# A change to a kernel

A Trainium2 kernel in Tile. Each change is traced through the code before it is run; then its result is given, and at the end why.

## The inputs

The reference program's inputs, by name, type and shape:

~~~text
x: float32 [2, 64, 256, 256]
L0_conv_img: float32 [2, 3, 512, 512]
L0_conv_w_pos: float32 [32, 64]
L0_conv_w_img: float32 [32, 3]
L0_conv_w_comp: float32 [64]
L1_conv_p1_in_w: float32 [256, 64]
L1_conv_p1_conv_w: float32 [128, 1, 4]
L1_conv_p1_conv_b: float32 [128]
L1_conv_p1_xproj_w: float32 [36, 128]
L1_conv_p1_dt_w: float32 [128, 4]
L1_conv_p1_dt_b: float32 [128]
L1_conv_p1_Alog: float32 [128, 16]
L1_conv_p1_D: float32 [128]
L1_conv_p1_out_w: float32 [64, 128]
L1_conv_p2_in_w: float32 [256, 64]
L1_conv_p2_conv_w: float32 [128, 1, 4]
L1_conv_p2_conv_b: float32 [128]
L1_conv_p2_xproj_w: float32 [36, 128]
L1_conv_p2_dt_w: float32 [128, 4]
L1_conv_p2_dt_b: float32 [128]
L1_conv_p2_Alog: float32 [128, 16]
L1_conv_p2_D: float32 [128]
L1_conv_p2_out_w: float32 [64, 128]
L1_conv_ln1_g: float32 [64]
L1_conv_ln1_b: float32 [64]
L1_conv_ln2_g: float32 [64]
L1_conv_ln2_b: float32 [64]
L2_conv_w_in: float32 [384, 64]
L2_conv_w_dw: float32 [384, 1, 3, 3]
L2_conv_fft_filter: float32 [384, 1, 1, 8, 5]
L2_conv_w_out: float32 [64, 192]
L3_conv_q_table: float32 [8, 8]
~~~

## The kernel

This version passes the check below. Parts that the changes do not touch are left out, as marked.

~~~python
import math
from contextlib import ExitStack
import numpy as np
import concourse.bass as bass
import concourse.tile as tile
from concourse import mybir
from concourse._compat import with_exitstack
F32 = mybir.dt.float32
BF16 = mybir.dt.bfloat16
AF = mybir.ActivationFunctionType
ALU = mybir.AluOpType
PSUM = bass.MemoryType.PSUM
DRAM = bass.MemoryType.DRAM
P = 128
C = 64
H = W = 256
HW = H * W
SUB = 512
NSUB = HW // SUB
DS = 16
RND = 1.5 * 2.0**23
def _resize_matrix(n_in, n_out):
    scale = n_in / n_out
    r = np.zeros((n_out, n_in))
    for o in range(n_out):
        w = np.maximum(0.0, 1.0 - np.abs(np.arange(n_in) - ((o + 0.5) * scale - 0.5)) / scale)
        r[o] = w / w.sum()
    return r
def _positions(n, d):
    div = np.exp(np.arange(0, d, 2, dtype=np.float32) * np.float32(-math.log(10000.0) / d))
    a = np.arange(n, dtype=np.float32)[None, :] * div[:, None]
    return np.stack([np.sin(a), np.cos(a)], axis=1).reshape(d, n)
def _fourier():
    basis, pick = [], []
    i, j = np.meshgrid(np.arange(8), np.arange(8), indexing="ij")
    for k2 in range(5):
        for k1 in range(8):
            edge = k2 in (0, 4)
            if edge and k1 > 4:
                continue
            angle = 2 * np.pi * ((k1 * i + k2 * j) % 8) / 8
            s = np.zeros((8, 5))
            if edge and k1 in (0, 4):
                s[k1, k2] = 1.0
                basis.append(np.cos(angle) / 8)
# ... lines 46 to 55 left out
def _dct():
    i, k = np.arange(8), np.arange(8)[:, None]
    d = np.cos(np.pi * (2 * i + 1) * k / 16) * np.where(k == 0, math.sqrt(1 / 8), math.sqrt(2 / 8))
    d = d.astype(np.float32).astype(np.float64)
    return np.einsum("ij,lk->iljk", d, d).reshape(64, 64)
def _two_patches(t, image_rows):
    m = np.zeros((2, 8, 8, 2, 8, 8))
    for p in range(2):
        m[p, :, :, p] = t.reshape(8, 8, 8, 8)
    m = m.transpose(0, 1, 2, 4, 3, 5)
    if image_rows:
        m = m.transpose(1, 0, 2, 3, 4, 5)
    return m.reshape(128, 128)
# ... lines 69 to 92 left out
class Kernel:
    def __init__(self, ctx, tc, a, out):
        self.tc, self.nc, self.a, self.out = tc, tc.nc, a, out
        self.const = ctx.enter_context(tc.tile_pool(name="const", bufs=1))
        self.dram = ctx.enter_context(tc.tile_pool(name="dram", bufs=1, space=DRAM))
        self.ident = self.load("c_ident")
        self.pair = self.load("c_pair")
        self.block = self.load("c_block")
    def load(self, name, pool=None):
        ap = self.a[name]
        t = (pool or self.const).tile(list(ap.shape), F32, name=f"t_{name}", tag=f"t_{name}")
        self.nc.sync.dma_start(t, ap)
        return t
    def load2(self, name, pool):
        ap = self.a[name]
        t = pool.tile([P, ap.shape[1]], F32, name=f"t_{name}", tag=f"t_{name}")
        for b in range(2):
            self.nc.sync.dma_start(t[b * C : (b + 1) * C], ap)
        return t
    def scratch(self, name, shape=(P, HW)):
        return self.dram.tile(list(shape), F32, name=name, tag=name)
    def new_stats(self, name):
        return self.const.tile([P, 132, 6], F32, name=name, tag="stats", bufs=2)
    def group_norm(self, name, stats, n):
        nc = self.nc
        with self.tc.tile_pool(name=f"gn_{name}", bufs=1) as pool, self.tc.tile_pool(
            name=f"gnp_{name}", bufs=1, space=PSUM
        ) as psum:
            mv = pool.tile([P, 2], F32, name="mv")
            nc.vector.bn_aggr(mv, stats[:, :n, :].rearrange("p n s -> p (n s)"))
            ps = psum.tile([P, 2], F32, name="gnps")
            nc.tensor.matmul(ps, self.pair, mv, start=True, stop=True)
            mg = pool.tile([P, 2], F32, name="mg")
            nc.vector.tensor_copy(mg, ps)
            d = pool.tile([P, 1], F32, name="d")
            nc.vector.tensor_sub(d, mv[:, 0:1], mg[:, 0:1])
            d2 = pool.tile([P, 1], F32, name="d2")
            nc.vector.tensor_mul(d2, d, d)
            ps2 = psum.tile([P, 1], F32, name="gnps2")
            nc.tensor.matmul(ps2, self.pair, d2, start=True, stop=True)
            var = pool.tile([P, 1], F32, name="var")
            nc.vector.scalar_tensor_tensor(var, mg[:, 1:2], 1e-5, ps2, ALU.add, ALU.add)
            half = pool.tile([P, 1], F32, name="half")
            nc.gpsimd.memset(half, -0.5)
            scale = self.const.tile([P, 1], F32, name=f"gns_{name}", tag=f"gns_{name}")
            nc.gpsimd.tensor_tensor(scale, var, half, ALU.pow)
            shift = self.const.tile([P, 1], F32, name=f"gnb_{name}", tag=f"gnb_{name}")
            nc.vector.scalar_tensor_tensor(shift, mg[:, 0:1], -1.0, scale, ALU.mult, ALU.mult)
        return scale, shift
    def affine_patches(self, pool, name, in_, coeffs, **kw):
        t = pool.tile([P, W // 16, P], F32, name=name, **kw)
        self.affine(
            t.rearrange("p g (i c) -> p i g c", c=16),
            in_.rearrange("p i (g c) -> p i g c", c=16),
            coeffs,
        )
        return t
    def affine(self, out, in_, coeffs):
        self.nc.scalar.activation(out, in_, AF.Identity, scale=coeffs[0], bias=coeffs[1])
    def input_stats(self, x):
# ... lines 153 to 155 left out
        with self.tc.tile_pool(name="in", bufs=3) as pool:
            for i in range(HW // n):
                t = pool.tile([P, n], F32, name="xin")
# ... lines 159 to 164 left out
    def resize(self, rimg):
        nc, a = self.nc, self.a
        with self.tc.tile_pool(name="rs", bufs=2) as pool, self.tc.tile_pool(
            name="rsp", bufs=2, space=PSUM
        ) as psum:
            rt = pool.tile([P, 4, 256], F32, name="rt", bufs=1)
            nc.sync.dma_start(rt, a["c_resize"].rearrange("(k p) n -> p k n", p=P))
            for i in range(6):
                src = pool.tile([P, 4, 512], F32, name="src")
                nc.sync.dma_start(src, a["img"][i].rearrange("(k p) w -> p k w", p=P))
                mid = pool.tile([P, 4, 256], F32, name="mid")
                for wt in range(4):
                    ps = psum.tile([P, 256], F32, name="rps")
# ... lines 178 to 182 left out
                dst = pool.tile([P, 2, 256], F32, name="dst")
                for ht in range(2):
                    ps = psum.tile([P, 256], F32, name="rps")
# ... lines 186 to 191 left out
    def layer0(self, x, y, coeffs):
        nc, tc, a = self.nc, self.tc, self.a
        R = 8
# ... lines 195 to 201 left out
        with ExitStack() as ctx:
            keep = ctx.enter_context(tc.tile_pool(name="l0k", bufs=1))
            pool = ctx.enter_context(tc.tile_pool(name="l0", bufs=2))
            pos = self.load("c_pos", keep)
            wc = self.load2("w_comp", keep)
            wcomp = keep.tile([P, P], F32, name="wcomp")
            nc.vector.tensor_scalar(wcomp, self.block, wc, None, ALU.mult)
            w_e = keep.tile([38, P], F32, name="w_e")
            w_y = keep.tile([32, P], F32, name="w_y")
# ... lines 211 to 216 left out
            by_row = keep.tile([P, H], F32, name="by_row")
            with tc.tile_pool(name="l0pr", bufs=1, space=PSUM) as psum:
                ps = psum.tile([P, H], F32, name="rowps")
                nc.tensor.matmul(ps, w_y, pos, start=True, stop=True)
                nc.vector.tensor_copy(by_row, ps)
            rts = [keep.tile([38, R, W], F32, name=f"rt{i}", tag=f"rt{i}") for i in range(2)]
            for t in rts:
                nc.vector.tensor_copy(t[0:32], pos.unsqueeze(1).to_broadcast([32, R, W]))
            gs = [keep.tile([P, R + 6, W + 4], F32, name=f"g{i}", tag=f"g{i}") for i in range(2)]
            es = [keep.tile([P, R + 6, W + 4], F32, name=f"e{i}", tag=f"e{i}") for i in range(2)]
            moved = {
                n: [
                    keep.tile([P, 2, W + 4], F32, name=f"mv{n}{i}", tag=f"mv{n}{i}")
# ... lines 230 to 236 left out
            p_l = ctx.enter_context(tc.tile_pool(name="l0pl", bufs=1, space=PSUM))
            p_e = ctx.enter_context(tc.tile_pool(name="l0pe", bufs=1, space=PSUM))
            p_f = ctx.enter_context(tc.tile_pool(name="l0pf", bufs=4, space=PSUM))
            p_s = ctx.enter_context(tc.tile_pool(name="l0ps", bufs=1, space=PSUM))
            p_o = ctx.enter_context(tc.tile_pool(name="l0po", bufs=1, space=PSUM))
            xt, fea, sq, pr, term = {}, {}, {}, {}, {}
            inner = slice(2, 2 + W)
            def load(k):
                if 0 <= k < nblk:
                    xt[k] = pool.tile([P, R, W], F32, name="xt", bufs=3)
                    nc.sync.dma_start(xt[k], xv[:, R * k : R * k + R])
                    nc.sync.dma_start(rts[k % 2][32:38], rv[:, R * k : R * k + R])
            def features(n):
                k, s = divmod(n, per)
                fea[n] = pool.tile([P, 2, W], F32, name="fea")
                self.affine(fea[n], xt[k][:, 2 * s : 2 * s + 2], coeffs)
            def embed(n):
                k, s = divmod(n, per)
                g, e = gs[k % 2], es[k % 2]
                rows = slice(4 + 2 * s, 6 + 2 * s)
                if s == 0 and k:
                    for t in (gs, es):
                        nc.scalar.copy(t[k % 2][:, 2:4], t[1 - k % 2][:, R + 2 : R + 4])
                pl = p_l.tile([P, 2, W], F32, name="pl")
                nc.tensor.matmul(pl, wcomp, fea[n], start=True, stop=True)
                pe = p_e.tile([P, 2, W], F32, name="pe")
                nc.tensor.matmul(
                    pe, w_e, rts[k % 2][:, 2 * s : 2 * s + 2], start=True, stop=True
                )
                sg = pool.tile([P, 2, W], F32, name="sg")
                nc.scalar.activation(sg, pl, AF.Sigmoid)
                for i in range(2):
                    r = 2 * n + i
                    nc.scalar.activation(
                        e[:, 4 + 2 * s + i, inner],
                        pe[:, i],
                        AF.Identity,
                        bias=by_row[:, r : r + 1],
# ... lines 275 to 278 left out
            def at(n):
                k, s = divmod(n, per)
                if s == per - 1 and k + 1 < nblk:
                    return gs[(k + 1) % 2], es[(k + 1) % 2], 2
                return gs[k % 2], es[k % 2], 4 + 2 * s
            def near(t, j, name):
                dy, dx = shift[name]
                return t[:, j + dy : j + dy + 2, 2 + dx : 2 + dx + W]
            def products(n):
                _, e, j = at(n)
                own = e[:, j : j + 2, inner]
                sq[n] = pool.tile([P, 2, W], F32, name="sq")
                nc.scalar.activation(sq[n], own, AF.Square)
                for name in "ABCD":
                    t = pool.tile([P, 2, W], F32, name="pr", bufs=8)
                    nc.gpsimd.tensor_tensor(t, own, near(e, j, name), ALU.mult)
                    pr[n, name] = t
            def score(t):
                pf = p_f.tile([P, 2, W], F32, name="pf")
                nc.tensor.matmul(pf, self.block, t, start=True, stop=True)
                return pf
            def mult(n, name, in_, pf):
                t = pool.tile([P, 2, W], F32, name="term", bufs=10)
                nc.vector.tensor_tensor(t, in_, pf, ALU.mult)
                term[n, name] = t
            def move(n, name, own, pf):
                t = moved[name][n % len(moved[name])]
                nc.vector.tensor_tensor(t[:, :, inner], own, pf, ALU.mult)
            def moved_to(n, name):
                dy, dx = shift[name]
                n -= dy // 2
                return moved[name][n % len(moved[name])][:, :, 2 - dx : 2 - dx + W]
            def add(eng, n, name, other):
                t = term[n, name]
                eng.tensor_add(t, t, other)
            load(0)
            load(1)
            E = mybir.EngineType
            with tc.manual_schedule(engines={E.PE, E.DVE, E.Activation, E.Pool, E.SP}):
                features(0)
                for t in range(nstep + 5):
                    if t and t % per == 0:
                        load(t // per + 1)
                    gated = embed(t) if t < nstep else None
# ... lines 323 to 326 left out
                    if 0 <= last < nstep:
                        acc = p_o.tile([P, 2, W], F32, name="acc")
# ... lines 329 to 331 left out
                    def out(name):
                        if acc is not None:
                            nc.tensor.matmul(
                                acc,
                                self.ident,
                                term.pop((last, name)),
                                start=name == "A",
                                stop=name == "D",
                            )
# ... lines 341 to 344 left out
                    if 0 <= n < nstep:
# ... lines 346 to 348 left out
                        part = p_s.tile([P, 2, W], F32, name="part")
# ... lines 350 to 365 left out
                    if acc is not None:
                        k, s = divmod(last, per)
                        yt = pool.tile([P, 2, W], F32, name="yt")
# ... lines 369 to 372 left out
    def load_turned(self, name, pool):
        ap = self.a[name]
        t = pool.tile(list(ap.shape), F32, name=f"t_{name}", tag=f"t_{name}")
        for i in range(4):
            self.nc.sync.dma_start(t[i::4], ap[32 * i : 32 * i + 32])
        return t
    def mamba_weights(self, m, keep):
        nc, a = self.nc, self.a
        w = {}
        with self.tc.tile_pool(name=f"mw{m}", bufs=1) as pool, self.tc.tile_pool(
            name=f"mwp{m}", bufs=1, space=PSUM
        ) as psum:
            def kept(name, shape, dt=F32):
                return keep.tile(shape, dt, name=f"{m}{name}", tag=f"{m}{name}")
# ... lines 387 to 389 left out
            taps = pool.tile([P, 4, P], F32, name=f"{m}taps")
            nc.sync.dma_start(taps, a[f"{m}conv_wT"].partition_broadcast(P))
            w["conv"] = kept("conv", [P, 4, P])
            def turned(t):
                return t.rearrange("p (i d) -> p d i", i=4)
            def straight(t):
                return t.rearrange("p (d i) -> p d i", i=4)
# ... lines 397 to 402 left out
            dt_in_t = pool.tile([4, P], F32, name=f"{m}dt_in")
            nc.vector.tensor_copy(straight(dt_in_t), turned(dt_in))
            ps = psum.tile([P, P], F32, name=f"{m}ps")
# ... lines 406 to 417 left out
            alog = pool.tile([P, 4, 4], F32, name=f"{m}alog")
# ... lines 419 to 423 left out
            ea = pool.tile([P, 4, 4], F32, name=f"{m}ea")
# ... lines 425 to 432 left out
            mo = pool.tile([P, 1], F32, name=f"{m}mo")
# ... lines 434 to 438 left out
    def softplus(self, out, in_, bias):
        self.nc.scalar.activation(out, in_, AF.Softplus, bias=bias)
    def layer1(self, x, y, coeffs):
        nc, tc, a = self.nc, self.tc, self.a
        T = SUB
        nch = HW // T
        stats = self.new_stats("stats_1")
        with ExitStack() as ctx:
            keep = ctx.enter_context(tc.tile_pool(name="l1k", bufs=1))
            ws = [self.mamba_weights(m, keep) for m in ("p1_", "p2_")]
            mean = keep.tile([P, P], F32, name="mean")
# ... lines 450 to 453 left out
            eps = keep.tile([P, 1], F32, name="eps")
            nc.vector.memset(eps, 1e-5)
            io = ctx.enter_context(tc.tile_pool(name="l1io", bufs=3))
            wide = ctx.enter_context(tc.tile_pool(name="l1w", bufs=3))
            pool = ctx.enter_context(tc.tile_pool(name="l1", bufs=2))
            states = ctx.enter_context(tc.tile_pool(name="l1s", bufs=2))
            spill = ctx.enter_context(tc.tile_pool(name="l1d", bufs=3, space=DRAM))
            p_mm = ctx.enter_context(tc.tile_pool(name="l1pm", bufs=3, space=PSUM))
            p_a = ctx.enter_context(tc.tile_pool(name="l1pa", bufs=3, space=PSUM))
            p_b = ctx.enter_context(tc.tile_pool(name="l1pb", bufs=1, space=PSUM))
            p_y = ctx.enter_context(tc.tile_pool(name="l1py", bufs=1, space=PSUM))
            state = {}
            for m in range(2):
                for b in range(2):
                    st = states.tile([P, 4, 4], F32, name=f"st{m}{b}", tag=f"st{m}{b}")
                    nc.vector.memset(st, 0.0)
                    state[m, b] = st
            def mm(out, lhsT, rhs, start=True, stop=True):
                nc.tensor.matmul(out, lhsT, rhs, start=start, stop=stop)
            xs, raw, last = {}, {}, [None, None]
            def padded(m, i):
                t = io.tile([P, T + 3], F32, name=f"xin{m}", tag=f"xin{m}")
                if i == 0:
                    nc.gpsimd.memset(t[:, 0:3], 0.0)
                else:
                    nc.scalar.copy(t[:, 0:3], last[m][:, T : T + 3])
                last[m] = xs[m, i] = t
                return t
            def load(i):
                if i < nch:
                    raw[i] = io.tile([P, T], F32, name="x1t", bufs=2)
                    nc.sync.dma_start(raw[i], x[:, i * T : (i + 1) * T])
            def front(m, i, t):
# ... lines 487 to 493 left out
                pv = [p_mm.tile([P, T], F32, name="mm") for _ in range(2)]
# ... lines 495 to 499 left out
                pr = [p_mm.tile([P, T], F32, name="mm")]
                mm(pr[0], w["res"][halves[0]], xin[halves[0], 3 : 3 + T])
                yield
                pr.append(p_a.tile([P, T], F32, name="da"))
                mm(pr[1], w["res"][halves[1]], xin[halves[1], 3 : 3 + T])
                u = pool.tile([P, 2, T], F32, name="u", bufs=3)
# ... lines 506 to 508 left out
                for b in range(2):
                    r = pool.tile([P, T], F32, name="res", bufs=8)
# ... lines 511 to 513 left out
                pd = [p_mm.tile([P, T], F32, name="mm") for _ in range(2)]
                for b in range(2):
                    mm(pd[b], w["dt"], u[:, b])
                pb = p_mm.tile([64, T], F32, name="mm")
# ... lines 518 to 520 left out
                delta = pool.tile([P, 2, T], F32, name="delta", bufs=1)
# ... lines 522 to 524 left out
                bc = pool.tile([64, T], F32, name="bc", bufs=3)
                nc.scalar.copy(bc, pb)
                du = pool.tile([P, 2, T], F32, name="du", bufs=1)
# ... lines 528 to 530 left out
                d_bc = spill.tile([2, 32, T], F32, name="d_bc")
                nc.sync.dma_start(d_bc.rearrange("b n t -> (b n) t"), bc)
                d_dl = spill.tile([2, P, T], F32, name="d_dl")
                nc.sync.dma_start(d_dl.rearrange("b c t -> c b t"), delta)
                yield
                d_dv = spill.tile([2, P, T], F32, name="d_dv")
# ... lines 537 to 539 left out
            def fetch(t, b):
                d_bc, d_dl, d_dv = t["spilt"]
                quads = [slice(32 * q, 32 * q + 32) for q in range(4)]
                for name, src in ("dl", d_dl), ("dv", d_dv):
                    s = t[name, b] = wide.tile([P, 4, T], F32, name=name)
                    for q in quads:
                        nc.sync.dma_start(s[q], src[b].rearrange("(d i) t -> d i t", i=4))
                c = t["cb", b] = wide.tile([P, 5, T], F32, name="cb")
# ... lines 548 to 554 left out
            def gate(t, b):
                r = t["res"][b]
                nc.vector.tensor_tensor(r, r, t.pop("py"), ALU.mult)
            def gate_first(t):
                r = t["res"][0]
                own_py = pool.tile([P, T], F32, name="own_py", bufs=1)
                nc.scalar.copy(own_py, t.pop("py"))
                nc.gpsimd.tensor_tensor(r, r, own_py, ALU.mult)
            def layer_norm(m, i, t):
                po = p_mm.tile([P, T], F32, name="mm")
# ... lines 565 to 567 left out
                sq = pool.tile([P, T], F32, name="lsq", bufs=1)
                nc.scalar.activation(sq, po, AF.Square)
                if m == 1:
                    own = io.tile([P, T], F32, name="x1r", bufs=1)
                    nc.sync.dma_start(own, x[:, i * T : (i + 1) * T])
                pq = p_mm.tile([P, T], F32, name="mm")
                mm(pq, mean, sq)
                own_po = pool.tile([P, T], F32, name="lpo", bufs=1)
# ... lines 576 to 582 left out
                out = padded(1, i)[:, 3:] if m == 0 else io.tile([P, T], F32, name="x2t", bufs=1)
# ... lines 584 to 593 left out
            FRONT = {(0, 1), (0, 3), (1, 3), (2, 3), (3, 3), (4, 3), (5, 1), (5, 3), (6, 0)}
            NORM, LATER = {(4, 4), (5, 3), (6, 3), (7, 1)}, {(0, 2), (2, 1)}
            def aside(n):
# ... lines 597 to 600 left out
                def d(b):
                    t["py"] = p_y.tile([P, T], F32, name="py")
                    mm(t["py"], ws[tasks[n][0]]["d"], t["u"][:, b], True, False)
                def at(g, k):
                    if (g, k) in LATER and n > 1:
                        next(ts[n - 1]["norm"], None)
                    if (g, k) == (6, 3):
                        gate_first(t)
                    if n and (g, k) in NORM:
                        next(t["norm"])
                    if (g, k) in FRONT:
                        next(ahead, None)
                    if g in (2, 6) and k == 3:
                        d(g // 4)
                    if g in (1, 5) and k == 3 and n + 1 < len(tasks):
                        fetch(ts[n + 1], g // 4)
                return at
# ... lines 618 to 621 left out
            E = mybir.EngineType
            with tc.manual_schedule(engines={E.PE, E.DVE, E.Activation, E.Pool, E.SP}):
# ... lines 624 to 628 left out
                def spread():
                    n, b, j = next(rows, (None, None, None))
                    if n is None:
                        return None
                    pb = p_b.tile([P, T], F32, name="pb")
                    rows_b = slice(32 * b, 32 * b + 32)
                    mm(pb, sel[rows_b, j], ts[n]["bc"][rows_b])
                    return pb
                def product(n, b, j):
                    t = ts[n]
                    h = pool.tile([P, 4, T], F32, name="h", bufs=5)
                    nc.gpsimd.tensor_tensor(
                        h,
                        t["dv", b],
                        t["cb", b][:, 0].unsqueeze(1).to_broadcast([P, 4, T]),
                        ALU.mult,
                    )
                    return h
                def direct_product(n, b, j):
                    nonlocal pb
                    h = pool.tile([P, 4, T], F32, name="h", bufs=5)
                    nc.vector.tensor_tensor(
                        h, ts[n]["dv", b], pb.unsqueeze(1).to_broadcast([P, 4, T]), ALU.mult
                    )
                    pb = spread()
                    return h
                pb, sums, rest = spread(), [], []
                ahead = {2: product(*groups[2]), 0: direct_product(*groups[0])}
                for g, (n, b, j) in enumerate(groups):
                    if b == j == 0:
                        beside = aside(n)
                    if j == 0:
                        st = states.tile([P, 4, 4], F32, name=f"st{tasks[n][0]}{b}")
                    t, m = ts[n], tasks[n][0]
                    h = ahead.pop(g)
                    for k in range(4):
                        if k == 2 and rest:
                            rest.pop()()
                        if b == 0 and j == k == 2 and n:
                            gate(ts[n - 1], 1)
                        beside(4 * b + j, k)
                        if k == 3 and len(sums) > 1:
                            sums.pop(0)()
                        if k == 3:
                            beside(4 * b + j, 4)
                        da = p_a.tile([P, T], F32, name="da")
                        nc.scalar.activation(
                            da, t["dl", b][:, k], AF.Exp, scale=ws[m]["a"][:, k, j : j + 1]
                        )
                        if k == 3 and g + 1 < len(groups) and j != 1:
                            ahead[g + 1] = direct_product(*groups[g + 1])
                        nc.vector.tensor_tensor_scan(
                            h[:, k], da, h[:, k], state[m, b][:, j, k : k + 1], ALU.mult, ALU.add
                        )
                    def behind(g=g, t=t, b=b, j=j, h=h, st=st):
                        nc.scalar.copy(st[:, j], h[:, :, T - 1])
                        c = t["cb", b][:, 1 + j].unsqueeze(1).to_broadcast([P, 4, T])
                        nc.gpsimd.tensor_tensor(h, h, c, ALU.mult)
                        if g + 3 < len(groups) and j == 3:
                            ahead[g + 3] = product(*groups[g + 3])
                    rest.append(behind)
                    def add_up(t=t, h=h, j=j):
                        for k in range(4):
                            mm(t["py"][32 * k : 32 * k + 32], quad, h[:, k], False, j == 3)
# ... lines 693 to 703 left out
    def layer2(self, x, y, coeffs):
        nc, tc, a = self.nc, self.tc, self.a
        HID = 192
# ... lines 707 to 716 left out
        }
        nstrip = H // 8
        with ExitStack() as ctx:
            keep = ctx.enter_context(tc.tile_pool(name="l2k", bufs=1))
            fwd, inv = self.load("c_fwd", keep), self.load("c_inv", keep)
            w_in = self.load2("w_inT", keep)
            feff = keep.tile([P, 2 * HID], F32, name="feff")
            diag = keep.tile([P, 9, P], F32, name="diag")
            with tc.tile_pool(name="l2w", bufs=1) as pool, tc.tile_pool(
                name="l2wp", bufs=1, space=PSUM
            ) as psum:
                pick, filt = self.load("c_pick", pool), self.load("filterT", pool)
                ps = psum.tile([P, 2 * HID], F32, name="fps")
# ... lines 730 to 732 left out
            for name, (c0, n, batches) in blocks.items():
                t = keep.tile([P, 9], F32, name=f"tap_{name}", tag=f"tap_{name}")
# ... lines 735 to 741 left out
            w_full = keep.tile([P, C], F32, name="w_full")
            nc.sync.dma_start(w_full, a["w_outT"][0:128])
            w_both = keep.tile([P, P], F32, name="w_both")
# ... lines 745 to 748 left out
            pool = ctx.enter_context(tc.tile_pool(name="l2", bufs=2))
            zpool = ctx.enter_context(tc.tile_pool(name="l2z", bufs=6))
            p_f = ctx.enter_context(tc.tile_pool(name="l2pf", bufs=2, space=PSUM))
            p_z = ctx.enter_context(tc.tile_pool(name="l2pz", bufs=2, space=PSUM))
            p_c = ctx.enter_context(tc.tile_pool(name="l2pc", bufs=1, space=PSUM))
            p_a = ctx.enter_context(tc.tile_pool(name="l2pa", bufs=1, space=PSUM))
            p_o = ctx.enter_context(tc.tile_pool(name="l2po", bufs=1, space=PSUM))
# ... lines 756 to 758 left out
            def load_half(n):
                s, h = divmod(n, 2)
                t = pool.tile([P, 8, P], F32, name="x2s")
                nc.sync.dma_start(t, xv[:, 8 * s : 8 * s + 8, P * h : P * h + P])
                x_half[n] = t
            def norm(t):
                xn = pool.tile([P, 4, P], F32, name="xn2", bufs=1)
                at = slice(64 * (t % 2), 64 * (t % 2) + 64)
                self.affine(
                    xn.rearrange("p g (i c) -> p i g c", c=16),
                    x_half[t // 2][:, :, at].rearrange("p i (g c) -> p i g c", c=16),
                    coeffs,
                )
                x_n[t] = xn
            def turn(t):
                pt = p_o.tile([P, 4, P], F32, name="po2")
                for g in range(4):
                    nc.tensor.transpose(pt[:, g], x_n[t][:, g], self.ident)
                xT = pool.tile([P, 4, P], F32, name="xT", bufs=1)
                nc.scalar.copy(xT, pt)
                x_T[t] = xT
            def fourier(t):
                pf = p_o.tile([P, 4, P], F32, name="po2")
                for g in range(4):
                    nc.tensor.matmul(pf[:, g], x_T[t][:, g], fwd, start=True, stop=True)
                xf = pool.tile([P, 4, P], F32, name="xf")
                nc.scalar.copy(xf, pf)
                x_f[t] = xf
            def hidden(t, g):
                ph = []
                for b in range(2):
                    half = slice(C * b, C * b + C)
                    p = p_f.tile([P, 2 * HID], F32, name="f")
                    nc.tensor.matmul(p, x_f[t][half, g], w_in[half], start=True, stop=True)
                    ph.append(p)
                return ph
            def scaled(t, g, ph, between):
                for b in range(2):
                    if b:
                        between()
                    o = pool.tile([P, 2 * HID], F32, name="gf", bufs=8)
                    nc.vector.tensor_tensor(o, feff, ph[b], ALU.mult)
                    gf[t, g, b] = o
            pairs = (("a1", "a2"), ("a0", "b2"), ("b1", "b0"))
            place = {name: (p, e) for p in range(3) for e, name in enumerate(pairs[p])}
            def frame(s):
                for p in range(3):
                    z[s, p] = zpool.tile([P, 2, 10, W + 2], F32, name="z")
            def image(u, p):
                t, e = divmod(u, 2)
                s, q = divmod(t, 4)
                pz = p_z.tile([P, 2, 8, 32], F32, name="pz")
                for k, name in enumerate(pairs[p]):
                    c0, n, batches = blocks[name]
                    for g in range(2):
                        for i, b in enumerate(batches):
                            nc.tensor.matmul(
                                pz[i * n : (i + 1) * n, k, :, 16 * g : 16 * g + 16],
                                gf[t, 2 * e + g, b][:, c0 : c0 + n],
                                inv,
                                start=True,
                                stop=True,
                            )
                c = 1 + 64 * q + 32 * e
                nc.scalar.copy(z[s, p][:, :, 2:10, c : c + 32], pz)
            def edges(s):
                for p in range(3):
                    t = z[s, p]
                    if s == 0:
                        nc.gpsimd.memset(t[:, :, 0:2], 0.0)
                    else:
                        nc.gpsimd.tensor_copy(t[:, :, 0:2], z[s - 1, p][:, :, 8:10])
                    if s < nstrip:
                        nc.gpsimd.memset(t[:, :, 2:10, 0 : W + 2 : W + 1], 0.0)
                    else:
                        nc.gpsimd.memset(t[:, :, 2], 0.0)
            def near(s, name, m0, r, k):
                dy, dx = k // 3, k % 3
                p, e = place[name]
                return z[s, p][:, e, m0 + dy : m0 + dy + r, dx : dx + W]
            def taps_of(eng, s, name, m0, r, first, last):
                box = {}
                def step(k):
                    w = taps[name][:, k : k + 1]
                    if k == 0:
                        box["t"] = first()
                        eng.tensor_scalar(box["t"], near(s, name, m0, r, 0), w, None, ALU.mult)
                        return
                    out = last(box["t"]) if k == 8 else box["t"]
                    eng.scalar_tensor_tensor(
                        out, near(s, name, m0, r, k), w, box["t"], ALU.mult, ALU.add
                    )
                return [lambda k=k: step(k) for k in range(9)], box
            def new_gl(s, h, i, r):
                t = pool.tile([P, 4, W], F32, name="gl", bufs=6)
                gl[s, h, i] = t
                return t[:, :r]
            def new_acc(r):
                return p_a.tile([P, 4, W], F32, name="acc")[:, :r]
            def gelu(t):
                nc.scalar.activation(t, t, AF.Gelu)
            late = []
            def flush():
                while late:
                    gelu(late.pop(0))
            def gate_pool(s, h, i, r=4):
                name, out = f"a{i}", []
                def step(m, n, k):
                    if k == 2:
                        flush()
                    w = taps[name][:, k : k + 1]
                    if m == k == 0:
                        new_gl(s, h, i, r)
                    acc = gl[s, h, i][:, m : m + n]
                    prod = acc
                    if k:
                        prod = pool.tile([P, 2, W], F32, name="prod", bufs=3)[:, :n]
                    nc.scalar.activation(
                        prod, near(s, name, 4 * h + m, n, k), AF.Copy, scale=w
                    )
                    if k:
                        nc.gpsimd.tensor_add(acc, acc, prod)
                    if k == 8:
                        late.append(acc)
                for m in range(0, r, 2):
                    for k in range(9):
                        out.append(lambda m=m, k=k: step(m, min(2, r - m), k))
                return out
            def gate_dve(s, h, i, r=4):
                ops, box = taps_of(
                    nc.vector,
                    s,
                    f"a{i}",
                    4 * h,
                    r,
                    lambda: new_acc(r),
                    lambda t: new_gl(s, h, i, r),
                )
                return ops[:8] + [lambda: (ops[8](), gelu(gl[s, h, i][:, :r]))]
            def value_dve(s, h, i, r=4):
                ops, box = taps_of(
                    nc.vector, s, f"b{i}", 4 * h, r, lambda: new_acc(r), lambda t: t
                )
                def gate():
                    t = gl[s, h, i][:, :r]
                    nc.vector.tensor_tensor(t, t, box["t"], ALU.mult)
                return ops + [gate]
            def value_late(s, h, i):
                box = {}
                def last(_):
                    box["v"] = pool.tile([P, 4, W], F32, name="value", bufs=1)
                    return box["v"]
                ops, _ = taps_of(nc.vector, s, f"b{i}", 4 * h, 4, lambda: new_acc(4), last)
                return ops, lambda: nc.gpsimd.tensor_tensor(
                    gl[s, h, i], gl[s, h, i], box["v"], ALU.mult
                )
            def gate_pe(s, h, i, r=4):
                out = []
                for m in range(0, r, 2):
                    n = min(2, r - m)
                    box = {}
                    def step(k, m=m, n=n, box=box):
                        if k == 0:
                            if m == 0:
                                new_gl(s, h, i, r)
                            box["t"] = p_c.tile([P, 2, W], F32, name="pcv")[:, :n]
                        nc.tensor.matmul(
                            box["t"],
                            diag[:, k],
                            near(s, f"a{i}", 4 * h + m, n, k),
                            start=k == 0,
                            stop=k == 8,
                        )
                        if k == 8:
                            nc.scalar.activation(gl[s, h, i][:, m : m + n], box["t"], AF.Gelu)
                    out += [lambda k=k, step=step: step(k) for k in range(9)]
                return out
            def rows(s, h, e):
                lo = 8 * s - 1 + 4 * h + 2 * e
                return max(lo, 0), min(lo + 2, H), max(lo, 0) - lo
            def reload(s, h, e):
                lo, hi, off = rows(s, h, e)
                t = pool.tile([P, 2, W], F32, name="xr", bufs=3)
                nc.sync.dma_start(t[:, off : off + hi - lo], xv[:, lo:hi])
                xres[s, h, e] = t
            def project(s, h, e):
                lo, hi, off = rows(s, h, e)
                po = p_o.tile([P, 2, W], F32, name="po2")
                r = off + hi - lo
                for b in range(2):
                    nc.tensor.matmul(
                        po[C * b : C * b + C, :r],
                        w_full,
                        gl[s, h, b][:, 2 * e : 2 * e + r],
                        start=True,
                        stop=False,
                    )
                nc.tensor.matmul(
                    po[:, :r], w_both, gl[s, h, 2][:, 2 * e : 2 * e + r], start=False, stop=True
                )
                return po
            count = [0]
            def finish(s, h, e, po):
                lo, hi, off = rows(s, h, e)
                at = slice(off, off + hi - lo)
                yt = xres.pop((s, h, e))[:, at]
                nc.vector.tensor_add(yt, yt, po[:, at])
                nc.vector.bn_stats(stats[:, count[0], :], yt.rearrange("p r w -> p (r w)"))
                count[0] += 1
                nc.sync.dma_start(yv[:, lo:hi], yt)
            def quota(n, i, parts):
                return n * (i + 1) // parts - n * i // parts
            E = mybir.EngineType
            with tc.manual_schedule(engines={E.PE, E.DVE, E.Activation, E.Pool, E.SP}):
                frame(0)
                edges(0)
                load_half(0)
                load_half(1)
                norm(0)
                turn(0)
                fourier(0)
                n_u = 8 * nstrip
                dve, pe, gps = [], [], []
                for u in range(n_u + 12):
                    t, odd = divmod(u, 2)
                    front = u < n_u
                    v = u - 9
                    s, j = divmod(v, 8)
                    if j == 0 and 0 <= s < nstrip:
                        dve, gps, gates = [], [], []
                        for h in range(2):
                            ops, late_gate = value_late(s, h, 2)
                            gates.append(late_gate)
                            dve += ops + value_dve(s, h, 1) + value_dve(s, h, 0)
                            gps += gate_pool(s, h, 1) + gate_pool(s, h, 2)
                        pe = gate_pe(s, 0, 0) + gate_pe(s, 1, 0)
                        n_pe = len(pe)
                        n_dve, n_gps = len(dve), len(gps)
                    if front:
                        if u % 4 == 2 and u // 4 + 2 < 2 * nstrip:
                            load_half(u // 4 + 2)
                        if not odd and t + 1 < 4 * nstrip:
                            norm(t + 1)
                    if u % 8 == 1 and 0 < u - 1 < n_u:
                        frame(u // 8)
                    out = None
                    if 0 <= v:
                        hv, part = divmod(v - 4, 4)
                        if 0 <= hv < 2 * nstrip and part in (0, 1):
                            reload(*divmod(hv, 2), part)
                        hv, part = divmod(v - 5, 4)
                        if 0 <= hv < 2 * nstrip and part in (0, 1):
                            out = (*divmod(hv, 2), part)
                    for g in range(2):
                        i = 2 * j + g
                        left = quota(n_dve, i, 16) if 0 <= v and dve else 0
                        if front:
                            ph = hidden(t, 2 * odd + g)
                        soon = min(2, left)
                        for _ in range(soon):
                            dve.pop(0)()
                        if front:
                            more = left > soon
                            scaled(t, 2 * odd + g, ph, lambda: dve.pop(0)() if more else None)
                            soon += more
                        if out and g == 1 and not odd:
                            finish(*out, po)
                        if out and g == odd:
                            po = project(*out)
                        images = ((0, 1), (2,))[g] if 0 < u <= n_u else ()
                        taps_pe = quota(n_pe, i, 14) if i < 14 and 0 <= v and pe else 0
                        if i == 8 and 0 <= s < nstrip:
                            gates.pop(0)()
                        for n in range(4):
                            if n < len(images):
                                image(u - 1, images[n])
                            if n < taps_pe:
                                pe.pop(0)()
                            if i < 14 and 0 <= v and gps:
                                for _ in range(quota(n_gps, 4 * i + n, 56)):
                                    gps.pop(0)()
                            if n == 1 and g == 0 and odd and front and t + 1 < 4 * nstrip:
                                fourier(t + 1)
                        for _ in range(left - soon):
                            dve.pop(0)()
                        if i == 14:
                            flush()
                            if 0 <= s < nstrip:
                                gates.pop(0)()
                                if s + 1 == nstrip:
                                    frame(nstrip)
                                edges(s + 1)
                        if out and g == 1 and odd:
                            finish(*out, po)
                        if g == 1 and not odd and front and t + 1 < 4 * nstrip:
                            turn(t + 1)
                assert not (dve or pe or gps)
                s = nstrip
                reload(s, 0, 0)
                for op in gate_pool(s, 0, 1, 1) + gate_pe(s, 0, 0, 1) + gate_dve(s, 0, 2, 1):
                    op()
                flush()
                for i in (2, 1, 0):
                    for op in value_dve(s, 0, i, 1):
                        op()
                finish(s, 0, 0, project(s, 0, 0))
        return self.group_norm("l3", stats, count[0])
    def layer3(self, x, y, coeffs):
        nc, tc, a = self.nc, self.tc, self.a
        xv = x.rearrange("p (h w) -> p h w", w=W)
        yv = y.rearrange("p (h w) -> p h w", w=W)
        with ExitStack() as ctx:
            keep = ctx.enter_context(tc.tile_pool(name="l3k", bufs=1))
            dct = self.load("c_dct", keep)
            q = keep.tile([P, 8, 1, 8], F32, name="q")
            nc.sync.dma_start(
                q.rearrange("p i o l -> p (i o l)"), a["q_table"].partition_broadcast(P)
            )
            nc.vector.reciprocal(q, q)
            rq = keep.tile([P, 8, 8, 8], F32, name="rq")
            nc.vector.tensor_copy(rq, q.to_broadcast([P, 8, 8, 8]))
            rq = rq.rearrange("p i n l -> p i (n l)")
            pool = ctx.enter_context(tc.tile_pool(name="l3", bufs=2))
            p_t = ctx.enter_context(tc.tile_pool(name="l3p", bufs=3, space=PSUM))
            for s in range(H // 8):
                rows = slice(8 * s, 8 * s + 8)
                xt = pool.tile([P, 8, W], F32, name="x3s", bufs=3)
                nc.sync.dma_start(xt, xv[:, rows])
                xn = self.affine_patches(pool, "xn3", xt, coeffs)
                v = pool.tile([P, 8, W], F32, name="v3")
                for k in range(4):
                    pt = p_t.tile([P, 4, P], F32, name="pt3")
                    for g in range(4):
                        nc.tensor.transpose(pt[:, g], xn[:, 4 * k + g], self.ident)
                    xT = pool.tile([P, 4, P], F32, name="xT3")
                    nc.scalar.copy(xT, pt)
                    pd = p_t.tile([P, 8, 64], F32, name="pd3")
                    for g in range(4):
                        nc.tensor.matmul(
                            pd[:, :, 16 * g : 16 * g + 16], xT[:, g], dct, start=True, stop=True
                        )
                    nc.vector.tensor_tensor(v[:, :, 64 * k : 64 * k + 64], rq, pd, ALU.mult)
                nc.vector.tensor_scalar(v, v, 127.0, -128.0, ALU.min, ALU.max)
                nc.vector.tensor_scalar(v, v, RND, RND, ALU.add, ALU.subtract)
                yt = pool.tile([P, 8, W], F32, name="y3s")
                nc.gpsimd.tensor_add(yt, v, xt)
                nc.sync.dma_start(yv[:, rows], yt)
    def run(self):
        x = self.a["x"]
        coeffs = self.input_stats(x)
        layers = (self.layer0, self.layer1, self.layer2, self.layer3)
        for i, layer in enumerate(layers):
            y = self.out if i == 3 else self.scratch(f"y{i}")
            coeffs = layer(x, y, coeffs)
            x = y
@with_exitstack
def tile_kernel(ctx: ExitStack, tc: tile.TileContext, a, out):
    Kernel(ctx, tc, a, out).run()
def _layout(i):
    a = {
        "x": i["x"].reshape(P, HW),
        "img": i["L0_conv_img"].reshape(6, 512, 512),
        "w_posT": i["L0_conv_w_pos"].T,
        "w_imgT": i["L0_conv_w_img"].T,
        "w_comp": i["L0_conv_w_comp"].reshape(C, 1),
        "w_inT": i["L2_conv_w_in"].T,
        "w_dw": i["L2_conv_w_dw"].reshape(384, 9),
        "filterT": i["L2_conv_fft_filter"].reshape(384, 40).T,
        "w_outT": i["L2_conv_w_out"].T,
        "q_table": i["L3_conv_q_table"].reshape(64),
    }
    for m in ("p1_", "p2_"):
        w = {k[len("L1_conv_") + 3 :]: v for k, v in i.items() if k.startswith(f"L1_conv_{m}")}
        a[f"{m}in_wT"] = w["in_w"].T
        a[f"{m}conv_wT"] = w["conv_w"].reshape(128, 4).T
        a[f"{m}conv_b"] = w["conv_b"].reshape(128, 1)
        a[f"{m}xproj_dt"] = w["xproj_w"][:4]
        a[f"{m}xproj_bcT"] = w["xproj_w"][4:].T
        a[f"{m}dt_wT"] = w["dt_w"].T
        a[f"{m}dt_b"] = w["dt_b"].reshape(128, 1)
        a[f"{m}Alog"] = w["Alog"]
        a[f"{m}D"] = w["D"].reshape(128, 1)
        a[f"{m}out_wT"] = w["out_w"].T
    for n in ("ln1_g", "ln1_b", "ln2_g", "ln2_b"):
        a[n] = i[f"L1_conv_{n}"].reshape(C, 1)
    return {**a, **_constants()}
def kernel(**inputs):
    import concourse.bacc as _bacc
    from concourse.bass_utils import run_bass_kernel_spmd as _run
    nc = _bacc.Bacc("TRN2", target_bir_lowering=False, num_devices=1)
    arrays, aps = {}, {}
    for name, v in _layout({k: np.asarray(v) for k, v in inputs.items()}).items():
        v = np.ascontiguousarray(v)
        arrays[f"in_{name}"] = v
        aps[name] = nc.dram_tensor(
            f"in_{name}", v.shape, mybir.dt.from_np(v.dtype), kind="ExternalInput"
        ).ap()
    out = nc.dram_tensor("out", (P, HW), F32, kind="ExternalOutput").ap()
    with tile.TileContext(nc) as tc:
        tile_kernel(tc, aps, out)
    r = _run(nc, [arrays], core_ids=[0])
    return r.results[0]["out"].reshape(2, C, H, W)
~~~

## The check

Each version is built for the chip and then run in the instruction-level simulator with its race detector on. The run must end, and the outputs must be finite and agree with the reference within bounds. A version can fail by a data race, a semaphore race, a deadlock, NaN or inf, wrong values, a read of memory that it has not written, or a refusal by the build. The simulator fills memory that was never written with NaN and refuses most reads of bytes that still belong to an earlier tile. Tile gives a tile its slot at its first write; tiles of one tag take their slots in the order in which the code first writes them, while other ready work may be reordered; a deadlock over slots is found when the kernel is built. The race detector takes semaphore waits and drains, with what follows from them, as order. Queue order serves between TensorE's matmuls and transposes, except in the row-tile case below; on another engine it does not order a compute instruction's write after an earlier compute instruction's read, whatever the distance. It also counts as data races, when nothing orders them, two engines on one PSUM bank and 32-partition quadrant, reads included; two matmuls from different row tiles of one tiling mode into one bank and quadrant; and two Pool instructions in which different Q7 cores both read or both write the same 16 partitions, the cores being counted from each operand's start partition. A wait on an engine's compute instruction covers its earlier compute instructions. Most reads of SBUF or PSUM bytes last written under another tensor's name are refused, padding included.

## Change 1, to the kernel above

~~~diff
--- before.py
+++ after.py
@@ -992,6 +992,14 @@
                             dve += ops + value_dve(s, h, 1) + value_dve(s, h, 0)
                             gps += gate_pool(s, h, 1) + gate_pool(s, h, 2)
                         pe = gate_pe(s, 0, 0) + gate_pe(s, 1, 0)
+                        if s + 1 == nstrip:
+                            frame(nstrip)
+                            edges(nstrip)
+                            dve += gate_dve(nstrip, 0, 2, 1)
+                            for i in (2, 1, 0):
+                                dve += value_dve(nstrip, 0, i, 1)
+                            gps += gate_pool(nstrip, 0, 1, 1)
+                            pe += gate_pe(nstrip, 0, 0, 1)
                         n_pe = len(pe)
                         n_dve, n_gps = len(dve), len(gps)
                     if front:
@@ -1045,9 +1053,8 @@
                             flush()
                             if 0 <= s < nstrip:
                                 gates.pop(0)()
-                                if s + 1 == nstrip:
-                                    frame(nstrip)
-                                edges(s + 1)
+                                if s + 1 < nstrip:
+                                    edges(s + 1)
                         if out and g == 1 and odd:
                             finish(*out, po)
                         if g == 1 and not odd and front and t + 1 < 4 * nstrip:
@@ -1055,12 +1062,6 @@
                 assert not (dve or pe or gps)
                 s = nstrip
                 reload(s, 0, 0)
-                for op in gate_pool(s, 0, 1, 1) + gate_pe(s, 0, 0, 1) + gate_dve(s, 0, 2, 1):
-                    op()
-                flush()
-                for i in (2, 1, 0):
-                    for op in value_dve(s, 0, i, 1):
-                        op()
                 finish(s, 0, 0, project(s, 0, 0))
         return self.group_norm("l3", stats, count[0])
     def layer3(self, x, y, coeffs):
~~~

### Trace

1. The diff, hunk by hunk.
 - Hunk 1, at `j == 0` of strip `s + 1 == nstrip` (31): `frame(32)` and `edges(32)` move here, touching tag `z` (6 buffers). Nine `gate_dve` and thirty `value_dve` ops join `dve` (tags `acc`, `gl`), nine `gate_pool` ops join `gps` (`gl`, `prod`), and nine `gate_pe` ops join `pe` (`pcv`, `gl`). `n_pe`, `n_dve` and `n_gps` are counted afterwards, so all quotas change.
 - Hunk 2, at `i == 14`: the frame is dropped, and `edges(s + 1)` runs only for `s + 1 < nstrip`.
 - Hunk 3, the tail: strip 32's taps, `flush()` and value loops go. `reload`, `project` and `finish` stay.

2. Frame timing. `v = u - 9`, so strip 31 starts at u = 257 with v = 248. Images run for `0 < u <= n_u` with n_u = 256, and the last, `image(255, ...)`, is issued at u = 256. Is z[31] complete when `edges(32)` copies rows 8:10 at u = 257? Yes, every image of strip 31 has been issued. `edges(31)` ran at u = 256 (s = 30, i = 14).

3. Slots of `z`. z[32] takes the three slots of z[30]. Strip 30's taps and the copy in `edges(31)` are all issued by the end of u = 256, so each reader is ahead of the new first write, and Tile's release waits cover it. `edges(32)` fills rows 0:2 by copy and row 2 by memset; with r = 1 and dy up to 2, the taps read only rows 0 to 2. No unwritten byte is read.

4. Quotas for strip 31.
 - dve: per h, `value_late` gives 9 and two `value_dve` give 20, so 58 for both. Adding 9 + 30 gives 97, over 16 parts.
 - gps: 4 × 18 = 72, plus 9 = 81, over 56 parts.
 - pe: 36 + 9 = 45, over 14 parts.
 Strips 0 to 30 keep 58, 72 and 36.

5. Do the values still meet finished gates? Index 18 of `dve` is the multiply of `value_dve(31, 0, 1)` into gl[31,0,1]. 97·3//16 = 18 and 97·4//16 = 24, so it is the first op at i = 3, popped in `for _ in range(soon)` before the `n` loop. `gate_pool(31, 0, 1)` ends at gps index 17. 81·12//56 = 17 and 81·13//56 = 18, so index 17 is issued at slot 12, which is i = 3, n = 0. The Gelu of rows 2:4 comes from `flush()` at index 20, slot 14 (i = 3, n = 2). The multiply is therefore issued ahead of the last tap and of that Gelu. Tile keeps program order on these bytes: an incomplete gate is multiplied by the value, then a further product is added and Gelu applied. With the old counts the multiply fell at i = 5 and the flush at i = 4. This is a wrong-value fault in rows 2:4, if the kernel gets to run.

6. Slots of `gl`, six buffers. Six tiles of strip 31 are written as follows.
 - The three of h = 0 come first, in the slots that `project(30, 0, 1)` frees at v = 246.
 - gl[31,1,1] is at gps index 36: 81·26//56 = 37, so slot 25, i = 6.
 - gl[31,1,0] has its first Gelu write at pe index 26: 45·9//14 = 28 and 45·8//14 = 25, so i = 8.
 - gl[31,1,2] is at gps index 54: 81·39//56 = 56 and 81·38//56 = 54, so slot 38, i = 9.
 `project(30, 1, 1)` is at v = 250 (j = 2), ahead of the h = 1 tiles, so these six fit.

7. The seventh tile. `gate_dve(32, 0, 2, 1)` occupies dve indices 58 to 66, and its ninth op calls `last`, which is `new_gl(...)`, and writes it. 97·11//16 = 66 and 97·12//16 = 72, so index 66 is the first op at i = 11: j = 5, g = 1, v = 253, u = 262. Which slot is free there? `project(31, 0, part)` follows `divmod(v - 5, 4)`: part 0 at v = 253, part 1 at v = 254. Part 1 still reads `gl[s, h, b][:, 2 * e : 2 * e + r]` of all three h = 0 tiles, and u = 263 is odd, so it is issued at g = 1, i = 13. The h = 1 tiles are read at v = 257 and 258. All six are held at i = 11, so the DVE write must wait for `project(31, 0, 1)`.

8. Can the PE reach `project(31, 0, 1)` while the DVE waits? It writes a `po2` tile, and `p_o` has `bufs=1`. The previous `po2` is that of `project(31, 0, 0)`, issued at u = 262, g = 0. Its reader is `nc.vector.tensor_add(yt, yt, po[:, at])` in `finish(31, 0, 0)`. For even u that is issued by `if out and g == 1 and not odd`, also at i = 11 but after the `soon` pops. `front` is false, left = 6 and soon = 2, so indices 66 and 67 precede it on the DVE.

9. The cycle:
 - DVE index 66 waits for a `gl` slot, freed by `project(31, 0, 1)`;
 - `project(31, 0, 1)` waits for the `po2` slot, freed by the add in `finish(31, 0, 0)`;
 - that add is behind index 66 in the DVE's queue.
 The Trainium skill's PSUM page says that VectorE's queue is strict FIFO, and `manual_schedule` names DVE among the engines kept in written order. First writes of one tag also keep their order, so another `gl` tile cannot remove the wait. Nothing else can release a slot.

10. Remaining places. `gate_pool(32)` first writes its `gl` tile at gps index 72, slot 50 (i = 12), and `gate_pe(32)` at pe index 44, i = 13; both are later in `gl` order. The `acc` tiles rotate on one buffer with DVE readers only. The new taps use operand forms the tail already had. The asserted lists do empty: i = 15 takes dve to 97, slot 55 takes gps to 81, i = 13 takes pe to 45.

11. Weighing. Two faults stand: values multiplied into unfinished gates (step 5) and the slot cycle between `gl` and `po2` (steps 7 to 9). The cycle holds on every schedule that keeps the written engine order, and is met while the kernel is built, before any value exists. The left-out lines of this layer set up weights and views and have no bearing on these counts. The forecast is a deadlock over slots.

Verdict before the run: it deadlocks (chance of passing: 2 in 100).

### Result

The version deadlocked.

~~~text
DeadlockException: Deadlock detected!
Tile pcv_102178 (needed by I-102179, InstMatmult from kernel.py::925) is waiting for a slot of tag 'pcv' (without tag= or offset=, a tile's tag is its name) of pool 'l2pc' (bufs=1); all of that tag's slots are held by pcv_102089.
Tile gl_102163 (needed by I-102164, InstTensorScalarPtr from kernel.py::848) is waiting for a slot of tag 'gl' (without tag= or offset=, a tile's tag is its name) of pool 'l2' (bufs=6); all of that tag's slots are held by gl_101837, gl_101840, gl_101934, gl_101997, gl_102027, gl_102115.
If the tiles on a line above must be live at the same time, raise bufs= for their tag or give some of them another tag.
  line 1158, in kernel: with tile.TileContext(nc) as tc:
~~~

## Trying a fix

Steps 7 to 9 found this fault: `gl_102163`, needed at line 848, is the seventh tile against six held slots; `pcv_102178` is stuck behind it. Strip 32's taps must follow `project(31, 0, 1)`, and strip 31's old counts must return, which also cures step 5.

~~~diff
--- before.py
+++ after.py
@@ -996,11 +996,13 @@
                             frame(nstrip)
                             edges(nstrip)
-                            dve += gate_dve(nstrip, 0, 2, 1)
-                            for i in (2, 1, 0):
-                                dve += value_dve(nstrip, 0, i, 1)
-                            gps += gate_pool(nstrip, 0, 1, 1)
-                            pe += gate_pe(nstrip, 0, 0, 1)
                         n_pe = len(pe)
                         n_dve, n_gps = len(dve), len(gps)
+                    if j == 0 and s == nstrip:
+                        dve = gate_dve(nstrip, 0, 2, 1)
+                        for i in (2, 1, 0):
+                            dve += value_dve(nstrip, 0, i, 1)
+                        gps = gate_pool(nstrip, 0, 1, 1) + [flush]
+                        pe = gate_pe(nstrip, 0, 0, 1)
+                        n_pe, n_dve, n_gps = 42, 16 * len(dve) // 6, 56
                     if front:
                         if u % 4 == 2 and u // 4 + 2 < 2 * nstrip:
~~~

From u = 265 the three h = 0 `gl` slots are free. Six parts remain: 104·6//16 = 39 empties `dve`, three `pe` taps per part take three parts, and ten `gps` entries end at i = 2, n = 1. The multiplies by values 1 and 0 come at i = 4 and 5, after both Gelus. The main risk is the still early `edges(32)`, whose reuse of z[30] has not yet run to the end; no space is added. Chance of passing: 92 in 100.

The patched version passed the check.

The run confirms that the taps at v = 256 to 258 get their slots and values, and that the early `edges(32)` holds; the patched version was not run on a chip. The patch cures the fault but gives up strip 32's overlap with strip 31's taps. "Strip 32's taps must follow `project(31, 0, 1)`" is too wide: only first writes of `gl` need its slots. Taps into `acc` might start earlier, untested.

## Why change 1 failed

The deciding rule is from the code and the message: engines in `manual_schedule` keep written order, and a slot is freed only when its tile's last reader is done. Before the change, strip 32's taps stood in the tail, behind every projection of strip 31. A second rule serves step 5: Tile keeps program order on the same bytes, so a gate's Gelu has to be issued before the multiply by its value.

On a chip. The build stops while the instructions are being ordered, so no program exists and nothing reaches a chip.

The trace in hindsight. Steps 6 to 9 decided it, and their counts hold. The cycle through `po2` follows from the code, but PE meets another leg first. At i = 11 it issues pe indices 35 to 37 of 45. Index 35 closes a `pcv` group, whose Gelu on Activation is issued behind `gelu(gl[s, h, i][:, :r])` of the blocked tile; index 36 needs the only `pcv` slot, which that Gelu has to free. Step 10 counted only the `gl` write of `gate_pe(32)` at index 44 and passed over that slot.

"Two faults stand" in step 11 is too few. The multiply of `value_dve(31, 0, 0)` is dve index 28, at i = 4 (97·4//16 = 24, 97·5//16 = 30), while the Gelu that first writes rows 2:4 of gl[31,0,0] is at pe index 17, at i = 5 (45·5//14 = 16, 45·6//14 = 19). Three more multiplies come early. For h = 1, dve index 47 is at i = 7 and its flush at gps index 56 is at i = 9, while dve index 57 is at i = 9 and its Gelu at pe index 35 is at i = 11. For strip 32, the multiply of `value_dve(32, 0, 1)` is dve index 86, popped at i = 14 just ahead of the `flush()` that issues its gate's Gelu. None of these multiplies was run, since the build stopped first. The patched version has none of them early: with counts 58, 72 and 36 the multiply at index 18 is at i = 5 behind the flush at i = 4, and the one at index 28 is at i = 7 behind the Gelu at i = 6. Those at indices 47 and 57 are at i = 13 and 15, behind the flush at i = 11 and the Gelu at i = 13, and strip 32's is at i = 4 of its own trips, behind the flush at i = 2.

To carry over. When work is appended to lists that quotas drain, recount at which trip each new tile is first written, and check that neither the reader freeing its slot nor anything that this reader waits for stands behind that first write on a queue, or waits for it in another way. Include the single-buffer PSUM tags used in between. A reader on another engine may be written later than the first write, if nothing on its way waits for that write. Recount too whether the items already in the lists still meet in the same order.
